# A change to a kernel

A Trainium2 kernel in raw Bass. Each change is traced through the code before it is run; then its result is given, and at the end why.

## The inputs

The reference program's inputs, by name, type and shape:

~~~text
L0_attn_a_x: float32 [4, 512, 128]
L0_attn_a_in_proj_w: float32 [256, 128]
L0_attn_a_conv_w: float32 [128, 8]
L0_attn_a_conv_b: float32 [128]
L0_attn_a_x_proj_w: float32 [40, 128]
L0_attn_a_dt_proj_w: float32 [128, 8]
L0_attn_a_dt_proj_b: float32 [128]
L0_attn_a_A_log: float32 [128, 16]
L0_attn_a_D_param: float32 [128]
L0_attn_a_out_proj_w: float32 [128, 128]
L0_attn_a_ln1_g: float32 [128]
L0_attn_a_ln1_b: float32 [128]
L0_attn_a_ln2_g: float32 [128]
L0_attn_a_ln2_b: float32 [128]
L0_attn_a_w1: float32 [512, 128]
L0_attn_a_b1: float32 [512]
L0_attn_a_w2: float32 [128, 512]
L0_attn_a_b2: float32 [128]
L0_attn_b_ln1_g: float32 [128]
L0_attn_b_ln1_b: float32 [128]
L0_attn_b_Wqkv: float32 [128, 384]
L0_attn_b_bqkv: float32 [384]
L0_attn_b_Wo: float32 [128, 128]
L0_attn_b_bo: float32 [128]
L0_attn_b_ln2_g: float32 [128]
L0_attn_b_ln2_b: float32 [128]
L0_attn_b_W1: float32 [128, 512]
L0_attn_b_b1: float32 [512]
L0_attn_b_W2: float32 [512, 128]
L0_attn_b_b2: float32 [128]
L0_ffn_gate_w: float32 [128, 24]
L0_ffn_gate_b: float32 [24]
L0_ffn_w1: float32 [24, 128, 512]
L0_ffn_b1: float32 [24, 512]
L0_ffn_w2: float32 [24, 512, 128]
L0_ffn_b2: float32 [24, 128]
~~~

## The kernel

This version passes the check below. Parts that the changes do not touch are left out, as marked.

~~~python
from contextlib import ExitStack
import numpy as np
import concourse.bass as bass
from concourse import mybir
P = 128
D = 128
NB = 4
T = 512
TT = T // P
NT = NB * TT
NS = 16
NCONV = 8
RANK = 8
FF = 512
FB = FF // P
NE = 24
# ... lines 17 to 19 left out
NH = 16
HD = 8
# ... lines 22 to 32 left out
LEAD = 4
# ... lines 34 to 40 left out
AX_X = mybir.AxisListType.X
class Core:
    def __init__(self, nc, ctx, io, out):
        self.nc, self.ctx, self.io, self.out = nc, ctx, io, out
        self.bank = ctx.enter_context(nc.psum_tensor("bank", [P, 8, T], F32))
# ... lines 46 to 49 left out
        self.ident = self.sb("ident", [P, P])
        self.identb = self.sb("identb", [P, P], BF16)
# ... lines 52 to 68 left out
    def sb(self, name, shape, dt=F32, ctx=None):
        return (ctx or self.ctx).enter_context(self.nc.sbuf_tensor(name, shape, dt))
    def sem(self, name, ctx=None):
        return (ctx or self.ctx).enter_context(self.nc.semaphore(name))
    def tiles(self, k):
        return self.bank[:, k, :].rearrange("p (t n) -> p t n", n=P)
class Stage:
    def __init__(self, core, tag):
        self.core, self.tag, self.ctx = core, tag, ExitStack()
        self.leading, self.sems = [], []
    def sb(self, name, shape, dt=F32):
        return self.core.sb(f"{self.tag}_{name}", shape, dt, self.ctx)
    def sem(self, name):
        s = self.core.sem(f"{self.tag}_{name}", self.ctx)
        self.sems.append(s)
        return s
# ... lines 85 to 106 left out
        self.st, self.tag = st, tag
    def sb(self, name, shape, dt=F32):
        return self.st.sb(f"{self.tag}_{name}", shape, dt)
    def sem(self, name):
        return self.st.sem(f"{self.tag}_{name}")
# ... lines 112 to 114 left out
    def __init__(self, st, name, of=None):
# ... lines 116 to 121 left out
        self.shift = st.sb(name + "_shift", [P, NT])
# ... lines 123 to 126 left out
        self.shift_ready = st.sem(name + "_shift_ready")
# ... lines 128 to 130 left out
def norm_stats(v, ln, src, b):
    tiles = range(b * TT, b * TT + TT)
# ... lines 133 to 162 left out
def keep_busy(pe, core, f, n, ident=None):
# ... lines 164 to 166 left out
def combine(v, core, added, b, layer):
    tiles = range(b * TT, b * TT + TT)
# ... lines 169 to 175 left out
class Experts:
    def __init__(self, core, st, layer, ln_in, room, banks=(2, 3)):
        self.core, self.layer, self.ln_in = core, layer, ln_in
        self.T_BANK, self.R_BANK = banks
        st = self.st = st.part(f"e{layer}")
        sb, sem, lead = st.sb, st.sem, st.lead
# ... lines 182 to 190 left out
        self.ones = sb("ones", [SLOT_TILES, P])
# ... lines 192 to 226 left out
        self.turned, self.xT_ready, self.score_ready, self.score_biased = \
# ... lines 228 to 252 left out
    def load_tables(self, sp):
        e, io = self, self.core.io
        sp.dma_start(e.gate_w[:], io["gate_w"]).then_inc(e.gate_in, 16)
        sp.dma_start(e.gate_b[:], io["gate_b"].partition_broadcast(P)).then_inc(e.gate_in, 16)
        for dst, name in ((e.iota_e, "iota_e"), (e.base_e, "base_e")):
            sp.dma_start(dst[:], io[name].partition_broadcast(P)).then_inc(e.tables_in, 16)
        for dst, name in ((e.below, "below"), (e.onesb, "onesb"), (e.spare, "spare"), (e.partition, "partition"),
                          (e.offset, "offset"), (e.ones, "ones")):
# ... lines 261 to 266 left out
        e, core = self, self.core
# ... lines 268 to 290 left out
    def send(self, g, b, k, tiles=range(TT)):
# ... lines 292 to 304 left out
        e, core = self, self.core
# ... lines 306 to 318 left out
        e, core = self, self.core
# ... lines 320 to 382 left out
        e, core, X, XF = self, self.core, self.core.X, self.core.XN
        bank, layer = core.bank, e.layer
# ... lines 385 to 455 left out
        e, core = self, self.core
# ... lines 457 to 464 left out
    def grade(self, pe, b):
        e, core = self, self.core
        pe.wait_ge(e.xT_ready, LEAD + b + 1)
        pe.wait_ge(e.place_ready, LEAD + b)
        for t in range(TT):
            mm = pe.matmul(core.bank[:, e.R_BANK, t * NE:t * NE + NE], e.xT[:, b % 2, t * P:t * P + P], e.gate_w[:],
                           start=True, stop=True)
        mm.then_inc(e.score_ready, 1)
    def rank(self, pe, b):
# ... lines 474 to 478 left out
        for t in range(1, TT):
            pe.matmul(out[:, t * NE:], e.onesb[:], flat(e.memberb[:, p, 0:TT - t, :]), start=False, stop=False,
                      skip_group_check=True)
# ... lines 482 to 485 left out
        pe.matmul(out.rearrange("p (t e) -> p t e", e=NE), e.onesb[:], e.carry[:, b, :].unsqueeze(1).to_broadcast([P, TT, NE]),
                  start=False, stop=True, skip_group_check=True).then_inc(e.rank_ready, 1)
    def tensor(self, pe):
        e, core = self, self.core
        bank = core.bank
# ... lines 491 to 502 left out
        def step(j, q):
            if e.has(j, 0, False):
                pe.wait_ge(core.slot_in[q], e.gathered + (j // AHEAD) * 16 + 16)
                pe.wait_ge(e.xsT_ready, LEAD + j - 1)
                pe.transpose(core.tiles(q % 2)[:, 0, :], e.xs[:, q, 0:D], core.ident[:]).then_inc(e.slot_turned, 1)
            if e.has(j, 1, False):
# ... lines 509 to 512 left out
                for f in range(FB):
                    mm = pe.matmul(core.tiles(2 + mp)[:, f, :], e.w1b[:, (q + 3) % 4, f * P:f * P + P],
                                   e.xsT[:, mp, :], start=True, stop=True)
                mm.then_inc(e.mm1_done, 1)
            if e.has(j, 2, False):
# ... lines 518 to 521 left out
                for f in range(FB):
                    mm = pe.matmul(core.tiles(4 + mp)[:, 0, :], e.hid[:, mp, f * P:f * P + P],
                                   core.w2all[:, bass.ds(x, 1), f, :].rearrange("p a n -> p (a n)"), start=(f == 0), stop=(f == FB - 1))
                mm.then_inc(e.mm2_done, 1)
        for j in range(SLOT_TILES + 2):
            step(j, j % AHEAD)
def mamba(core, st):
    nc, io, bank, X = core.nc, core.io, core.bank, core.X
# ... lines 530 to 537 left out
    w1 = st.sb("w1", [P, FF])
    b1 = st.sb("b1", [P, FB])
# ... lines 540 to 547 left out
    nothing = st.sb("nothing", [P, ZERO_ROWS * ROW])
# ... lines 549 to 569 left out
    YZ = DX
# ... lines 571 to 578 left out
    a_exp, a_ready = st.sem("a_exp"), st.sem("a_ready")
# ... lines 580 to 599 left out
    with nc.Block() as block:
        W_LOADS = 11
        @block.sync
        def _(sp):
            def load_x(b):
                sp.dma_start(X[:, b * TT:b * TT + TT, :], io["x"][b].rearrange("(t p) d -> p t d", p=P)).then_inc(x_in[b], 16)
            load_x(0)
            sp.dma_start(core.ident[:], io["ident"]).then_inc(core.consts_in, 16)
            load_x(1)
            sp.dma_start(vec[:], io["vec_a"]).then_inc(vec_in, 16)
            sp.dma_start(convw[:], io["conv_w"]).then_inc(vec_in, 16)
            sp.dma_start(win[:], io["in_proj_t"]).then_inc(win_in, 16)
            load_x(2)
            load_x(3)
            sp.dma_start(pick_s[:], io["pick"]).then_inc(pick_in, 16)
            sp.dma_start(a_neg[:], io["a_log"]).then_inc(alog_in, 16)
            sp.dma_start(wx[:, 0:RANK], io["x_proj_t"][:, 0:RANK]).then_inc(w_in, 16)
            for r in range(3):
                sp.dma_start(wx[:, RANK + 32 * r:RANK + 32 * r + 32],
                             io["x_proj_t"][:, RANK:RANK + 32]).then_inc(w_in, 16)
            sp.dma_start(wdt[:], io["dt_proj_t"]).then_inc(w_in, 16)
            sp.dma_start(wout[:], io["out_proj_t"]).then_inc(w_in, 16)
            sp.dma_start(w1[:], io["a_w1_t"]).then_inc(w_in, 16)
            sp.dma_start(b1[:], io["a_b1_t"]).then_inc(w_in, 16)
            sp.dma_start(w2[:], io["a_w2_t"].rearrange("(f p) n -> p f n", p=P)).then_inc(w_in, 16)
            sp.dma_start(b2[:], io["a_b2"].partition_broadcast(P)).then_inc(w_in, 16)
            sp.dma_start(core.identb[:], io["identb"]).then_inc(w_in, 16)
            for x in range(0, NE, LOAD_EXPERTS):
                sp.dma_start(core.w1all[:, x:x + LOAD_EXPERTS, :],
                             io["e_w1"][x:x + LOAD_EXPERTS].rearrange("e d f -> d e f")).then_inc(core.experts_in, 16)
# ... lines 630 to 643 left out
        def _(g):
# ... lines 645 to 653 left out
            for k in range(NB * NS):
                if on_pool(k + 2):
                    g.wait_ge(b_copied, pool_drives(k + 3))
                    g.tensor_tensor(dbx[3], dbx[3], DX[:, (k + 2) // NS, :],
                                    ALU.mult).then_inc(pool_dbx_ready, 1)
# ... lines 659 to 661 left out
                g.tensor_tensor(hc[:, k % 4, :], h[:, k % 2, :], c_sb[:, k % 2, :], ALU.mult).then_inc(hc_ready, 1)
# ... lines 663 to 665 left out
            g.wait_ge(w_in, 16 * W_LOADS)
# ... lines 667 to 699 left out
        def _(act):
# ... lines 701 to 703 left out
            def turned(b):
# ... lines 705 to 736 left out
            act.wait_ge(w_in, 16 * W_LOADS)
# ... lines 738 to 747 left out
            act.wait_ge(a_ready, 1)
# ... lines 749 to 764 left out
            def bend(b):
                act.wait_ge(ffn_ready, LEAD + b - 1)
                for f in range(FB):
                    act.wait_ge(h1_ready, LEAD + FB * b + f + 1)
                    act.activation(hT[b % 2][:, f, :], bank[:, 4 + f, :], ACT.Relu,
                                   bias=b1[:, f:f + 1]).then_inc(h1_relu, 1)
# ... lines 771 to 784 left out
        def _(v):
# ... lines 786 to 793 left out
            for j in range(PE_TAPS):
                v.tensor_scalar(taps[:, j, :], core.ident[:], convw[:, j:j + 1], None, ALU.mult).then_inc(taps_ready, 1)
            v.tensor_scalar(dskip[:], core.ident[:], vec[:, DSKIP:DSKIP + 1], None, ALU.mult).then_inc(taps_ready, 1)
# ... lines 797 to 811 left out
            def split(b):
# ... lines 813 to 817 left out
                v.tensor_tensor(rest[:], bank[0:96, 3, :], BC[:, b, :], ALU.subtract).then_inc(split_step, 1)
# ... lines 819 to 822 left out
                v.tensor_tensor(BC[64:96, b, :], rest[64:96, :], mid[64:96, :], ALU.subtract).then_inc(bc_split, 1)
# ... lines 824 to 837 left out
            v.tensor_scalar(a_neg[:], a_neg[:], -1.0, None, ALU.mult).then_inc(a_ready, 1)
# ... lines 839 to 842 left out
            v.scalar_tensor_tensor(out=EXPV, in0=DX[:], scalar=1.0, in1=EXPV,
                                   op0=ALU.subtract, op1=ALU.subtract).then_inc(delta_step, 1)
            v.wait_ge(delta_step, 1)
            v.wait_ge(relu_ready, LEAD + NB)
            v.tensor_tensor(RELU, RELU, EXPV, ALU.subtract).then_inc(delta_step, 1)
# ... lines 848 to 852 left out
            v.tensor_tensor(DX[:], DELTA[:], XC[:], ALU.mult).then_inc(dx_ready, 1)
            v.wait_ge(dx_ready, 1)
            def drive(k):
                v.wait_ge(b_ready, LEAD + k + 1)
                v.wait_ge(h_ready, LEAD + k - 3)
                v.tensor_tensor(dbx[k % 4], bank[:, 4 + k % 2, :], DX[:, k // NS, :], ALU.mult).then_inc(dbx_ready, 1)
            def scan(k):
# ... lines 860 to 865 left out
                v.tensor_tensor_scan(h[:, k % 2, :], decay[:, k % 2, :], dbx[k % 4],
                                     0.0, ALU.mult, ALU.add).then_inc(h_ready, 1)
            def gate(b):
                v.wait_ge(hc_summed, LEAD + NS * b + NS)
                v.tensor_tensor(YZ[:, b, :], bank[:, b % 2, :], SZ[:, b, :], ALU.mult).then_inc(yz_ready, 1)
# ... lines 871 to 920 left out
        def _(pe):
# ... lines 922 to 933 left out
            def convolve(b):
                pe.wait_ge(xpad_ready, LEAD + b + 1)
                pe.wait_ge(late_done, LEAD + b - 1)
                for j in range(PE_TAPS):
                    mm = pe.matmul(bank[:, b % 2, :], taps[:, j, :], xpad[b % 2][:, j:j + T],
                                   start=(j == 0), stop=(j == PE_TAPS - 1))
                mm.then_inc(conv_ready, 1)
# ... lines 941 to 961 left out
            pe.wait_ge(w_in, 16 * W_LOADS)
# ... lines 963 to 1005 left out
            for b in range(NB):
                pe.wait_ge(yz_ready, b + 1)
                for t in range(TT):
                    mm = pe.matmul(core.tiles(4 + b)[:, t, :], YZ[:, b, t * P:t * P + P], wout[:], start=True, stop=True)
                mm.then_inc(proj_ready, 1)
# ... lines 1011 to 1024 left out
            def feed_forward(b, tiles=range(TT)):
# ... lines 1026 to 1028 left out
                for t in tiles:
                    for f in range(FB):
                        mm = pe.matmul(core.tiles(p)[:, t, :], hT[p][:, f, t * P:t * P + P], w2[:, f, :],
                                       start=(f == 0), stop=(f == FB - 1))
                if TT - 1 in tiles:
                    mm.then_inc(ffn_ready, 1)
# ... lines 1035 to 1062 left out
def attention(core, st):
    nc, io, bank, X = core.nc, core.io, core.bank, core.X
    UNITS = NB * NH // 4
    ROWS = 6 * HD
# ... lines 1067 to 1071 left out
    stacks = nc.dram_tensor("stacks", (2, NB, NH, ROWS, T), BF16).ap()
# ... lines 1073 to 1079 left out
    wo = st.sb("wo", [P, D])
    bo, b2 = st.sb("bo", [P, D]), st.sb("b2", [P, D])
    w1, b1 = st.sb("w1", [P, FF]), st.sb("b1", [P, FB])
    w2 = st.sb("w2", [P, FB, D])
    hide = st.sb("hide", [P, 2, 2, P], BF16)
# ... lines 1085 to 1088 left out
    turned = st.sb("turned", [P, 2, T])
    uT = [turned[:, p, :] for p in range(2)]
    front = st.sb("front", [P, 5 * T])
    qk = front[:, 3 * T:].rearrange("p (x n) -> p x n", n=T)
    tabs = st.sb("tabs", [P, NE * D])
    hT = [core.work[:, NB * p:NB * p + NB, :] for p in range(2)]
# ... lines 1095 to 1105 stand in the diff
    token_major = lambda x: x.rearrange("p b (t d) -> p (b t) d", d=D)
    oT = turned[:, 0, :]
    rsum = st.sb("rsum", [P, TT, 4])
    XA = V
    spaces = [tabs[:, 0:4 * T].bitcast(BF16).rearrange("p (s n) -> p s n", n=T), hT[0][:].rearrange("p f n -> p (f n)").bitcast(BF16)
              .rearrange("p (s n) -> p s n", n=T)]
    QS, KS = ([spaces[q // 2][:, 4 * (q % 2) + 2 * x:4 * (q % 2) + 2 * x + 2, :] for q in range(4)] for x in range(2))
    parts = [front[:, 0:3 * T].bitcast(BF16).rearrange("p (i n) -> p i n", n=T), hT[0][:].rearrange("p f n -> p (f n)").bitcast(BF16)
# ... lines 1114 to 1120 stand in the diff
    un_turned, uT_ready, q_ready, k_ready = map(st.lead, ("un_turned", "uT_ready", "q_ready", "k_ready"))
    qk_ready, rot_ready, v_ready, v_kept = map(st.lead, ("qk_ready", "rot_ready", "v_ready", "v_kept"))
# ... lines 1123 to 1129 stand in the diff
    shift_hi, shift_ready = st.lead("shift_hi"), st.lead("shift_ready")
    shift_turned, low_ready = st.lead("shift_turned"), st.lead("low_ready")
    av_done = [st.lead(f"av_done{n}") for n in range(3)]
    oT_ready, oT_turned, rsum_ready, a_ready = map(st.lead, ("oT_ready", "oT_turned", "rsum_ready", "a_ready"))
    at_turned, aT_ready, proj_ready, xa_ready, xa_added = map(st.sem, ("at_turned", "aT_ready", "proj_ready", "xa_ready", "xa_added"))
    xa_turned, xaT_ready, h1_ready, h1_gelu = map(st.lead, ("xa_turned", "xaT_ready", "h1_ready", "h1_gelu"))
    ffn_ready, x_done, bias_added = st.lead("ffn_ready"), st.lead("x_done"), st.sem("bias_added")
    part_copied, rest_ready = [st.sem(f"part_copied{n}") for n in range(2)], st.sem("rest_ready")
# ... lines 1138 to 1144 stand in the diff
    pair_of = lambda u, n: (ROUNDS[len(PEAKS) * u + n], ROUNDS[len(PEAKS) * u + n] + 1)
    group = lambda a, n=ROWS: slice(64 * a, 64 * a + n)
    scores_of = lambda q, k: FIRST + 2 * ((q + k) % 2)
    def sweep(eng, prepare, step):
        prepare()
        for q in range(4):
            step(q, 0, q, 2, first=(q == 0))
        with eng.Fori(1, UNITS // 4 - 1) as i:
            for q in range(4):
                step(i * 4 + q, i, q, 2)
        for q in range(4):
# ... lines 1156 to 1162 stand in the diff
    room = dict(scratch=spare, w1b=spare, rows1=front[:, 0:NT * ROW], xT=turn_odd[:].rearrange("p a n -> p (a n)"), b2all=tabs[:],
                xs=v_tiles[:, 0:AHEAD * ROW], hid=v_tiles[:, AHEAD * ROW:], ysb=plain[:, 0:4 * D], xsT=plain[:, 4 * D:6 * D])
# ... lines 1165 to 1169 left out
    A_BANK, P_BANK, X_BANK = (0, 0, 0, 1), (1, 1, 1, 1), (0, 1, 0, 1)
    with nc.Block() as block:
        @block.sync
        def _(sp):
            for dst, name in ((vec, "vec_b"), (wqkv, "wqkv")):
                sp.dma_start(dst[:], io[name]).then_inc(qkv_in, 16)
# ... lines 1176 to 1183 stand in the diff
            sp.dma_start(w2[:], io["b_w2"].rearrange("(f p) n -> p f n", p=P)).then_inc(w_in, 16)
            e.load_tables(sp)
# ... lines 1186 to 1196 left out
            def load(u, q):
                for x, S in ((0, QS), (1, KS)):
                    src = flat[x, bass.ds(u * 4, 4)].rearrange("(a s) r n -> a r s n", a=2)
                    for a in range(2):
                        sp.dma_start(S[q][64 * a:64 * a + ROWS, :, :], src[a]).then_inc(unit_in[q], 16)
# ... lines 1202 to 1209 stand in the diff
            for x in range(2):
                for p in range(2):
# ... lines 1212 to 1222 stand in the diff
        @block.gpsimd
        def _(g):
            def times_cos(b):
# ... lines 1226 to 1228 left out
                for x in range(2):
                    g.wait_ge(rope_ready, LEAD + 2 * b + x - 3)
                    g.tensor_tensor(side[b % 2][:, x, :], qk[:, x, :], cos[:], ALU.mult).then_inc(cos_ready, 1)
# ... lines 1232 to 1240 left out
            norm_pool(g, core, ln_0, 1)
            times_cos(3)
# ... lines 1243 to 1249 stand in the diff
                g.memset(va[p][:, :, :, HD:HD + 1], 1.0).then_inc(va_set, 1)
            g.wait_ge(va_set, 4)
# ... lines 1252 to 1266 left out
            g.wait_ge(w_in, 16 * W_LOADS)
# ... lines 1268 to 1297 left out
            g.wait_ge(av_done[2], LEAD + UNITS - 2)
# ... lines 1299 to 1332 left out
        def _(act):
# ... lines 1334 to 1356 left out
            def keep_v(b):
                act.wait_ge(v_ready, LEAD + b + 1)
                act.activation(V[:, b * TT:b * TT + TT, :], core.tiles(6), ACT.Identity).then_inc(v_kept, 1)
# ... lines 1360 to 1387 left out
            def keep_shift(u, p):
                act.wait_ge(shift_turned, LEAD + u + 1)
                act.activation(low[p][:], low_turned, ACT.Identity).then_inc(low_ready, 1)
            def keep_output(u):
                act.wait_ge(av_done[2], LEAD + u + 1)
                act.wait_ge(oT_turned, LEAD + u)
                act.activation(oT[:], bank[:, 7, :], ACT.Identity).then_inc(oT_ready, 1)
# ... lines 1395 to 1401 left out
            def prepare():
                keep_shift(0, 0)
            def step(u, i, q, more, first=False):
                for k in range(STEPS):
                    act.wait_ge(scored, LEAD + STEPS * u + k + 1)
# ... lines 1407 to 1420 stand in the diff
            act.wait_ge(w_in, 16 * W_LOADS)
            def bend(b):
                act.wait_ge(ffn_ready, LEAD + b - 1)
                for f in range(FB):
                    act.wait_ge(h1_ready, LEAD + FB * b + f + 1)
                    act.activation(hT[b % 2][:, f, :], bank[:, H_BANK[f], :], ACT.Gelu,
                                   bias=b1[:, f:f + 1]).then_inc(h1_gelu, 1)
# ... lines 1428 to 1439 left out
        def _(v):
# ... lines 1441 to 1444 left out
            def times_sin(b):
                for x in range(2):
# ... lines 1447 to 1449 left out
                    v.tensor_tensor(turnedqk[b % 2][:, x, :], core.bank[:, ROT[x], :], sin[:], ALU.mult).then_inc(sin_ready, 1)
# ... lines 1451 to 1456 left out
            def take_first(b):
                for x in range(2):
                    t = turnedqk[b % 2][:, x, :]
                    v.wait_ge(part_copied[0], 2 * b + x + 1)
                    v.tensor_tensor(t, t, part[b % 2][x][0], ALU.subtract).then_inc(rest_ready, 1)
            def take_second(b):
                for x in range(2):
# ... lines 1464 to 1477 stand in the diff
            v.wait_ge(rope_in, 16 * 3)
            times_sin(0)
# ... lines 1480 to 1483 left out
                rotate(b)
                take_second(b - 1)
# ... lines 1486 to 1515 stand in the diff
                v.tensor_tensor(A[:, bass.ds(u // 4 * TT, TT), bass.ds(u % 4 * 32, 32)]
                                .rearrange("p t (h d) -> p t h d", d=HD), o[:, :, :, 0:HD],
                                rsum[:].unsqueeze(3).to_broadcast([P, TT, 4, HD]), ALU.mult).then_inc(a_ready, 1)
            def add_skip(b):
# ... lines 1520 to 1523 left out
                v.tensor_tensor(XA[:, t, :], core.tiles(P_BANK[b]), XB[:, t, :], ALU.add).then_inc(xa_ready, 1)
# ... lines 1525 to 1527 left out
            def scale_xa(b):
                v.wait_ge(ln_2.mean_var_ready, b * TT + TT)
                v.wait_ge(ln_2.rstd_ready, b + 1)
                for t in range(TT):
                    i = b * TT + t
                    v.tensor_scalar(UN2[b][:, t, :], XA[:, i, :], ln_2.mv[:, i, 0:1], ln_2.rs[:, i:i + 1],
# ... lines 1534 to 1546 stand in the diff
                if more == 0:
                    add_skip(2)
                    measure_xa(2)
                    scale_xa(1)
                if not first:
                    normalise(u - 1)
                if more == 1:
                    add_skip(1)
                    measure_xa(1)
                    scale_xa(0)
# ... lines 1557 to 1564 stand in the diff
            def finish(b):
                v.wait_ge(xa_added, b + 1)
                v.wait_ge(ffn_ready, LEAD + b + 1)
                v.tensor_tensor(X[:, b * TT:b * TT + TT, :], X[:, b * TT:b * TT + TT, :], core.tiles(b % 2),
# ... lines 1569 to 1589 left out
        def _(pe):
            def turn_un(b):
                pe.wait_ge(ln_1.normed, b * TT + TT)
                for t in range(TT):
                    tr = pe.transpose(core.tiles(UN_BANK[b])[:, t, :], UN[:, b * TT + t, :], core.ident[:])
# ... lines 1595 to 1598 left out
            for b in range(NB):
# ... lines 1600 to 1606 left out
                for t in range(TT):
                    mm = pe.matmul(core.tiles(6)[:, t, :], uT[b % 2][:, t * P:t * P + P], wqkv[:, 2 * D:],
                                   start=True, stop=True)
                mm.then_inc(v_ready, 1)
# ... lines 1611 to 1614 left out
                for x in range(2):
                    pe.wait_ge(sin_ready, LEAD + 2 * b + x - 1)
                    pe.wait_ge(qk_ready, LEAD + 2 * b + x + 1)
# ... lines 1618 to 1627 stand in the diff
                    for h in range(2):
# ... lines 1629 to 1652 stand in the diff
                first_peaks(0, 0)
                pe.wait_ge(qk_ready, LEAD + 2 * NB)
                pe.wait_ge(sin_ready, LEAD + 2 * NB)
                pe.wait_ge(v_kept, LEAD + NB)
                for n in range(1, len(PEAKS)):
                    first_peaks(0, n)
                    keep_busy(pe, core, 7, 1, core.identb)
                pe.wait_ge(unit_in[1], 64)
                first_peaks(1, 0)
                turn_shift(0, 0)
                for n in range(1, len(PEAKS)):
                    first_peaks(1, n)
                    if n < 3:
                        keep_busy(pe, core, 7, 1, core.identb)
# ... lines 1667 to 1677 stand in the diff
                pe.wait_ge(exp_ready, LEAD + STEPS * u + k - 1)
                if k < 2:
                    mm = score(q, f, k, 0, 0)
                elif k < 4:
                    score(q, f, k - 2, 3, 0)
                    mm = score(q, f, k - 2, 1, P)
                else:
                    score(q, f, 0, 2, 0)
                    mm = score(q, f, 1, 2, 2 * P)
                mm.then_inc(scored, 1)
            def outputs(p, kt):
                w = T - kt * P
                for j in range(4):
                    a, s = j // 2, j % 2
                    k, col = ((s, 0), (2 + s, P), (4, 2 * P * s), (2 + s, 0))[kt]
                    mm = pe.matmul(bank[32 * j:32 * j + 32, 7, kt * P:], va[p][:, kt, j, :], prob[k][:, a, col:col + w],
                                   start=(kt == 0), stop=(kt == 2), skip_group_check=True)
                return mm
            def last_outputs(u, p):
                pe.wait_ge(cleared, LEAD + STEPS * u + 5)
                outputs(p, 2).then_inc(av_done[2], 1)
# ... lines 1699 to 1705 stand in the diff
                    pe.wait_ge(peak_read, LEAD + NP * UNITS)
                pe.wait_ge(a_ready, LEAD + 4 * b + 4)
                pe.wait_ge(aT_ready, b)
                for t in range(TT):
                    tr = pe.transpose(core.tiles(A_BANK[b])[:, t, :], A[:, b * TT + t, :], core.ident[:])
                tr.then_inc(at_turned, 1)
            def project_a(b):
                pe.wait_ge(aT_ready, b + 1)
                pe.wait_ge(xa_ready, b)
                for t in range(TT):
                    mm = pe.matmul(core.tiles(P_BANK[b])[:, t, :], aT[b][:, t * P:t * P + P], wo[:], start=True, stop=True)
                mm.then_inc(proj_ready, 1)
            def turn_xa(b):
# ... lines 1719 to 1722 left out
                for t in range(TT):
                    tr = pe.transpose(core.tiles(X_BANK[b])[:, t, :], UN2[b][:, t, :], core.ident[:])
# ... lines 1725 to 1771 stand in the diff
                for f in range(FB):
                    pe.wait_ge(h1_gelu, LEAD + FB * b + f - FB + 1)
                    pe.matmul(bank[:, H_BANK[f], :], w1[:, f * P:f * P + P], row(UT, b),
                              start=True, stop=True).then_inc(h1_ready, 1)
            def feed_forward(b, tiles=range(TT)):
# ... lines 1777 to 1779 left out
                for t in tiles:
                    for f in range(FB):
                        mm = pe.matmul(core.tiles(p)[:, t, :], hT[p][:, f, t * P:t * P + P], w2[:, f, :],
                                       start=(f == 0), stop=(f == FB - 1))
                if TT - 1 in tiles:
                    mm.then_inc(ffn_ready, 1)
            early, late = range(TT // 2), range(TT // 2, TT)
            last_outputs(UNITS - 1, 1)
            hidden(0)
            pe.wait_ge(a_ready, LEAD + UNITS - 1)
            turn_output(UNITS - 1)
# ... lines 1791 to 1818 left out
def build(nc, io, out):
    with ExitStack() as ctx:
        core = Core(nc, ctx, io, out)
        st = Stage(core, "m")
# ... lines 1823 to 1825 left out
        st = Stage(core, "t")
        with st.ctx:
            attention(core, st)
def constants():
    bf16 = mybir.dt.np(BF16)
    line = lambda x: np.ascontiguousarray(x, dtype=np.float32).reshape(-1)
    tile = np.arange(SLOT_TILES)
    inverse = (np.float32(1.0) / np.float32(10000.0) ** (np.arange(0, HD, 2, dtype=np.float32) / np.float32(HD))).astype(np.float32)
    angle = np.tile(np.arange(T, dtype=np.float32)[None, :] * np.tile(inverse, 2)[:, None], (NH, 1))
    swap = np.zeros((HD, HD), np.float32)
    for d in range(HD // 2):
        swap[d + HD // 2, d] = -1.0
# ... lines 1838 to 1851 stand in the diff
                numbers=(P * np.arange(TOPK * NT)[None, :] + np.arange(P)[:, None]).astype(np.float32),
                partition=np.arange(P, dtype=np.float32)[:, None],
                spare=(P * (TOPK * NT + np.arange(SLOT_TILES))[None, :] + np.arange(P)[:, None]).astype(np.float32),
                below=np.triu(np.ones((P, P)), 1).astype(bf16),
                onesb=np.ones((P, P), bf16))
def layout(i):
    a = {k: np.asarray(v) for k, v in i.items()}
    A, B, E = "L0_attn_a_", "L0_attn_b_", "L0_ffn_"
    col = lambda x: x.reshape(-1, P).T
    return dict(
        x=a[A + "x"], in_proj_t=a[A + "in_proj_w"].T, conv_w=a[A + "conv_w"],
        vec_a=np.stack([a[A + n] for n in ("ln1_g", "ln1_b", "conv_b", "dt_proj_b", "D_param", "ln2_g", "ln2_b")], 1),
        x_proj_t=a[A + "x_proj_w"].T, dt_proj_t=a[A + "dt_proj_w"].T, a_log=a[A + "A_log"],
        out_proj_t=a[A + "out_proj_w"].T, a_w1_t=a[A + "w1"].T, a_b1_t=col(a[A + "b1"]),
        a_w2_t=a[A + "w2"].T, a_b2=a[A + "b2"],
        vec_b=np.stack([a[B + n] for n in ("ln1_g", "ln1_b", "ln2_g", "ln2_b")] +
                       [a[B + "bqkv"][0:D], a[B + "bqkv"][D:2 * D]], 1),
        wqkv=a[B + "Wqkv"], bv=a[B + "bqkv"][2 * D:], wo=a[B + "Wo"], bo=a[B + "bo"],
        b_w1=a[B + "W1"], b_b1_t=col(a[B + "b1"]), b_w2=a[B + "W2"], b_b2=a[B + "b2"],
        gate_w=a[E + "gate_w"], gate_b=a[E + "gate_b"], e_w1=a[E + "w1"], e_w2=a[E + "w2"],
        e_b1_t=a[E + "b1"].reshape(NE * FB, P).T, e_b2=a[E + "b2"].reshape(-1),
    )
def kernel(**inputs):
# ... lines 1875 to 1878 left out
    io = {k: nc.dram_tensor(f"in_{k}", v.shape, mybir.dt.from_np(v.dtype), kind="ExternalInput").ap()
# ... lines 1880 to 1884 left out
~~~

## The check

Each version is built for the chip and then run in the instruction-level simulator with its race detector on. The run must end, and the outputs must be finite and agree with the reference within bounds. A version can fail by a data race, a semaphore race, a deadlock, NaN or inf, wrong values, a read of memory that it has not written, or a refusal by the build. The simulator fills memory that was never written with NaN and refuses most reads of bytes that still belong to an earlier tile.

## Change 1, to the kernel above

~~~diff
--- before.py
+++ after.py
@@ -1095,11 +1095,13 @@
     ropes = A[:].rearrange("p (b t) d -> p b (t d)", t=TT)
     side, turnedqk = ([x[:, 2 * i:2 * i + 2, :] for x in (ropes, hT[1])] for i in range(2))
     va = [tabs[:, (4 + p) * T:(5 + p) * T].rearrange("p (t h c) -> p t h c", h=4, c=32) for p in range(2)]
-    peak = [st.sb(f"peak{p}", [P, TT, 2, 2]) for p in range(2)]
-    shift = [st.sb(f"shift{p}", [P, TT, 2, 64], BF16) for p in range(2)]
-    low = [turned[:, 1, p * T // 2:(p + 1) * T // 2].bitcast(BF16) for p in range(2)]
-    low_turned = bank[:, 6, 0:T // 2].bitcast(BF16)
-    spread = st.sb("spread", [P, 4, P], BF16)
+    peak = [st.sb(f"peak{p}", [P, 2, 2, TT]) for p in range(2)]
+    shift = [st.sb(f"shift{p}", [P, 2, 2, 2, TT], BF16) for p in range(2)]
+    SHIFTS = 8 * TT
+    low = [st.sb(f"low{p}", [SHIFTS, P], BF16) for p in range(2)]
+    low_turned = bank[0:SHIFTS, 6, T - P // 2:].bitcast(BF16)
+    shifts = nc.dram_tensor("shifts", (2, SHIFTS, P), BF16).ap()
+    shift_rows = shifts.rearrange("p (r s t) n -> p r s (t n)", s=2, t=TT)
     UN = core.UN
     un_halves = UN[:].rearrange("p t d -> p (t d)").rearrange("p (k a n) -> p k a n", k=2, a=2)
     prob = [un_halves[:, 0], un_halves[:, 1], hT[1][:, 0:2, :], hT[1][:, 2:4, :], turn_odd[:]]
@@ -1114,7 +1116,7 @@
              .rearrange("p (i n) -> p i n", n=T)]
     part = [[[parts[p][:, 3 * x + i, :] for i in range(3)] for x in range(2)] for p in range(2)]
     qkv_in, rope_in, w_in = st.sem("qkv_in"), st.sem("rope_in"), st.sem("w_in")
-    low_set, va_set = st.sem("low_set"), st.sem("va_set")
+    va_set = st.sem("va_set")
     ln_0, ln_2, ln_next = (Norm(st, n) for n in ("ln_0", "ln_2", "ln_next"))
     ln_1 = Norm(st, "ln_1", of=ln_0)
     added = [st.sem("first_added"), st.sem("second_added")]
@@ -1123,7 +1125,8 @@
     cos_ready, sin_ready, rope_ready = map(st.lead, ("cos_ready", "sin_ready", "rope_ready"))
     part_ready = [st.sem(f"part_ready{x}") for x in range(2)]
     part_out = [[st.sem(f"part_out{x}_{p}") for p in range(2)] for x in range(2)]
-    unit_in = [st.sem(f"unit_in{q}") for q in range(4)]
+    unit_in, shift_in = ([st.sem(f"{n}{q}") for q in range(4)] for n in ("unit_in", "shift_in"))
+    ends_in, shift_out = st.sem("ends_in"), [st.sem(f"shift_out{p}") for p in range(2)]
     va_ready = st.lead("va_ready")
     peak_scored, peak_read = st.lead("peak_scored"), st.lead("peak_read")
     scored, exp_ready, cleared = map(st.lead, ("scored", "exp_ready", "cleared"))
@@ -1138,7 +1141,11 @@
     PEAKS = [(3, (0,)), (3, (1,)), (2, (0,)), (2, (1,)), (1, (0, 1)), (0, (0, 1))]
     NP = 2 * len(PEAKS)
     STEPS = 5
-    ACROSS, FIRST, LAST = (0, 1), 2, 4
+    FIRST, LAST = 2, 4
+    HALVES = ((2, 0), (0, 1), (0, 0), (2, 1), (1, 1), (1, 0), (3, 0), (4, 1), (4, 0), (3, 1), (5, 1), (5, 0))
+    home = lambda n, a: 6 if n in (2, 3) else a
+    homes = [home(*x) for x in HALVES]
+    freed_by = lambda i: max(j for j in range(i - NP, i) if homes[j] == homes[i])
     ROUNDS = (0, 2, 4, 0, 2, 4, 0, 2, 4, 2, 4, 0)
     read_before = lambda r: max([i + 1 for i in range(r) if ROUNDS[i] == ROUNDS[r]], default=0)
     read_of = lambda f: max(i + 1 for i in range(len(ROUNDS)) if ROUNDS[i] == f)
@@ -1156,7 +1163,7 @@
             step(UNITS - 4 + q, UNITS // 4 - 1, q, min(2, 3 - q))
     def after(i, q, n):
         return i + (q + n) // 4, (q + n) % 4
-    W_LOADS = 8
+    W_LOADS = 7
     UT = A[:].rearrange("p (b t) d -> p b (t d)", t=TT)
     plain = A[:].rearrange("p t d -> p (t d)")
     spare = UN[:].rearrange("p t d -> p (t d)")
@@ -1176,8 +1183,7 @@
             sp.dma_start(bv[:], io["bv"].partition_broadcast(P)).then_inc(qkv_in, 16)
             for dst, name in ((rot, "rot"), (cos, "cos"), (sin, "sin")):
                 sp.dma_start(dst[:], io[name]).then_inc(rope_in, 16)
-            for dst, name in ((hide, "hide"), (spread, "spread"),
-                              (wo, "wo"), (w1, "b_w1"), (b1, "b_b1_t")):
+            for dst, name in ((hide, "hide"), (wo, "wo"), (w1, "b_w1"), (b1, "b_b1_t")):
                 sp.dma_start(dst[:], io[name]).then_inc(w_in, 16)
             for dst, name in ((bo, "bo"), (b2, "b_b2")):
                 sp.dma_start(dst[:], io[name].partition_broadcast(P)).then_inc(w_in, 16)
@@ -1202,8 +1208,21 @@
             keep(0, 0)
             for x in range(2):
                 sp.wait_ge(part_out[x][0], 16 * PLACED)
+            def load_ends(q):
+                for a in range(2):
+                    sp.dma_start(KS[q][64 * a + ROWS:64 * a + ROWS + 2, :, :], io["ends"]).then_inc(ends_in, 16)
+            def load_shift(u, i, q):
+                sp.wait_ge(low_ready, LEAD + u + 1)
+                p = q % 2
+                sp.dma_start(shifts[p], low[p][:]).then_inc(shift_out[p], 16)
+                sp.wait_ge(shift_out[p], 16 * (i * 2 + q // 2 + 1))
+                for a in range(2):
+                    r = 64 * a + ROWS
+                    sp.dma_start(QS[q][r:r + 2, :, :], shift_rows[p][2 * a:2 * a + 2]).then_inc(shift_in[q], 16)
             load(0, 0)
             load(1, 1)
+            load_ends(0)
+            load_ends(1)
             keep(1, 1)
             keep(2, 0)
             keep(3, 1)
@@ -1212,11 +1231,17 @@
                     sp.wait_ge(part_out[x][p], 16 * PLACED * 2)
             load(2, 2)
             load(3, 3)
+            load_ends(2)
+            load_ends(3)
+            load_shift(0, 0, 0)
             with sp.Fori(0, UNITS // 4 - 1) as i:
                 for q in range(4):
                     u = i * 4 + q
+                    load_shift(u + 1, *after(i, q, 1))
                     sp.wait_ge(scored, LEAD + STEPS * u + STEPS)
                     load(u + 4, q)
+            for q in range(1, 4):
+                load_shift(UNITS - 4 + q, UNITS // 4 - 1, q)
             sp.wait_ge(xa_turned, LEAD + NB)
             e.load_bias(sp)
             e.sync(sp)
@@ -1243,7 +1268,6 @@
             norm_pool(g, core, ln_0, 2)
             norm_pool(g, core, ln_0, 3)
             for p in range(2):
-                g.memset(shift[p][:], 0.0).then_inc(low_set, 1)
                 g.memset(va[p][:], 0.0).then_inc(va_set, 1)
             g.wait_ge(va_set, 2)
             for p in range(2):
@@ -1407,14 +1431,14 @@
                     act.wait_ge(av_done[k // 2], LEAD + u)
                     f = scores_of(q, k)
                     act.activation(prob[k], bank[:, f:f + 2, :], ACT.Exp, scale=SCALE).then_inc(exp_ready, 1)
-                    if k == 1 and not first:
+                    if k == 0 and more:
+                        keep_shift(u + 1, 1 - q % 2)
+                    if k == 0 and not first:
                         keep_output(u - 1)
                     if more == 1 and k % 2 == 0:
                         turned_a(k // 2)
                     if more == 0 and k in (1, 3, 4):
                         turned_xa((1, 3, 4).index(k))
-                if more:
-                    keep_shift(u + 1, 1 - q % 2)
             sweep(act, prepare, step)
             keep_output(UNITS - 1)
             act.preload_act_table(ACT.Gelu)
@@ -1464,14 +1488,20 @@
                     v.wait_ge(part_copied[1], 2 * b + x + 1)
                     v.tensor_tensor(part[b % 2][x][2], turnedqk[b % 2][:, x, :], part[b % 2][x][1],
                                     ALU.subtract).then_inc(part_ready[x], 1)
-            def read_peaks(u, p, n, across=ACROSS):
+            def read_half(p, n, a, f):
                 qt, ss = PEAKS[n]
                 w = (qt + 1) * P
+                v.tensor_reduce(peak[p][:, a, ss[0]:ss[-1] + 1, qt],
+                                bank[:, f, 0:len(ss) * w].rearrange("p (j n) -> p j n", n=w),
+                                AX_X, ALU.max).then_inc(peak_read, 1)
+            def read_first(u, n):
                 for a in range(2):
                     v.wait_ge(peak_scored, LEAD + NP * u + 2 * n + a + 1)
-                    v.tensor_reduce(peak[p][:, qt, a, ss[0]:ss[-1] + 1],
-                                    bank[:, across[a], 0:len(ss) * w].rearrange("p (j n) -> p j n", n=w),
-                                    AX_X, ALU.max).then_inc(peak_read, 1)
+                    read_half(u, n, a, pair_of(u, n)[a])
+            def read_peaks(u, p, halves):
+                for i in halves:
+                    v.wait_ge(peak_scored, LEAD + NP * u + i + 1)
+                    read_half(p, *HALVES[i], homes[i])
             for b in range(NB):
                 join(b)
             v.wait_ge(qkv_in, 16 * 3)
@@ -1486,30 +1516,29 @@
             times_sin(NB - 1)
             take_first(NB - 2)
             rotate(NB - 1)
-            read_peaks(0, 0, 0, pair_of(0, 0))
+            read_first(0, 0)
             take_second(NB - 2)
-            read_peaks(0, 0, 1, pair_of(0, 1))
+            read_first(0, 1)
             take_first(NB - 1)
-            read_peaks(0, 0, 2, pair_of(0, 2))
+            read_first(0, 2)
             take_second(NB - 1)
-            v.wait_ge(low_set, 2)
             def split_peaks(u, p):
                 v.wait_ge(peak_read, LEAD + NP * u + NP)
                 apart(v, core)
-                v.tensor_scalar(shift[p][:, :, :, 0:2], peak[p][:], -1.0, None, ALU.mult).then_inc(shift_hi, 1)
+                v.tensor_scalar(shift[p][:, :, 0, :, :], peak[p][:], -1.0, None, ALU.mult).then_inc(shift_hi, 1)
                 v.wait_ge(shift_hi, LEAD + u + 1)
                 apart(v, core)
-                v.scalar_tensor_tensor(out=shift[p][:, :, :, 32:34], in0=peak[p][:], scalar=-1.0,
-                                       in1=shift[p][:, :, :, 0:2], op0=ALU.mult, op1=ALU.subtract).then_inc(shift_ready, 1)
+                v.scalar_tensor_tensor(out=shift[p][:, :, 1, :, :], in0=peak[p][:], scalar=-1.0,
+                                       in1=shift[p][:, :, 0, :, :], op0=ALU.mult, op1=ALU.subtract).then_inc(shift_ready, 1)
             def prepare():
                 for n in range(3, len(PEAKS)):
-                    read_peaks(0, 0, n, pair_of(0, n))
+                    read_first(0, n)
                 split_peaks(0, 0)
                 for n in range(len(PEAKS)):
-                    read_peaks(1, 1, n, pair_of(1, n))
+                    read_first(1, n)
             def normalise(u):
                 v.wait_ge(oT_turned, LEAD + u + 1)
-                o = core.tiles(6).rearrange("p t (h c) -> p t h c", c=32)
+                o = core.tiles(7).rearrange("p t (h c) -> p t h c", c=32)
                 v.reciprocal(rsum[:], o[:, :, :, HD]).then_inc(rsum_ready, 1)
                 v.wait_ge(rsum_ready, LEAD + u + 1)
                 apart(v, core)
@@ -1534,13 +1563,10 @@
                                     ALU.subtract, ALU.mult).then_inc(ln_2.normed, 1)
             def step(u, i, q, more, first=False):
                 p = q % 2
-                if more > 1:
-                    read_peaks(u + 2, p, 0)
                 if more:
                     split_peaks(u + 1, 1 - p)
                 if more > 1:
-                    for n in range(1, 4):
-                        read_peaks(u + 2, p, n)
+                    read_peaks(u + 2, p, range(6))
                 if more == 1:
                     add_skip(0)
                     measure_xa(0)
@@ -1557,8 +1583,7 @@
                 if more == 0:
                     scale_xa(2)
                 if more > 1:
-                    for n in range(4, len(PEAKS)):
-                        read_peaks(u + 2, p, n)
+                    read_peaks(u + 2, p, range(6, NP))
             sweep(v, prepare, step)
             normalise(UNITS - 1)
             e.number_rows(v)
@@ -1618,10 +1643,10 @@
                     pe.matmul(bank[:, ROT[x], :], rot[:], qk[:, x, :], start=True, stop=True).then_inc(rot_ready, 1)
             pe.wait_ge(w_in, 16 * W_LOADS)
             pe.wait_ge(uT_ready, LEAD + NB)
-            def cross(u, q, n, a, across):
+            def cross(q, n, a, f):
                 qt, ss = PEAKS[n]
                 w = (qt + 1) * P
-                out = [bank[:, across[a], i * w:i * w + w] for i in range(len(ss))]
+                out = [bank[:, f, i * w:i * w + w] for i in range(len(ss))]
                 for i, s in enumerate(ss):
                     pe.matmul(out[i], QS[q][group(a), s, qt * P:qt * P + P], KS[q][group(a), s, 0:w],
                               start=True, stop=False, skip_group_check=True)
@@ -1629,24 +1654,19 @@
                         mm = pe.matmul(out[i][:, qt * P:], hide[group(a, 64), 0, h, :], hide[group(a, 64), 1, h, :],
                                        start=False, stop=(h == 1), skip_group_check=True)
                 mm.then_inc(peak_scored, 1)
-            def peaks(u, q, n):
-                for a in range(2):
-                    pe.wait_ge(peak_read, LEAD + NP * u + 2 * n - 1 + a)
-                    cross(u, q, n, a, ACROSS)
+            def peaks(u, q, i):
+                pe.wait_ge(peak_read, LEAD + NP * u + freed_by(i) + 1)
+                cross(q, *HALVES[i], homes[i])
             def first_peaks(u, n):
                 seen = read_before(len(PEAKS) * u + n)
                 for a in range(2):
                     if seen:
                         pe.wait_ge(peak_read, LEAD + 2 * seen - 1 + a)
-                    cross(u, u, n, a, pair_of(u, n))
+                    cross(u, n, a, pair_of(u, n)[a])
             def turn_shift(u, p):
                 pe.wait_ge(shift_ready, LEAD + u + 1)
-                pe.wait_ge(a_ready, LEAD + u - 1)
                 apart(pe, core)
-                for t in range(TT):
-                    mm = pe.transpose(low_turned[:, t * P:t * P + P], shift[p][:, t, :, :].rearrange("p a n -> p (a n)"),
-                                      core.identb[:])
-                mm.then_inc(shift_turned, 1)
+                pe.transpose(low_turned, shift[p][:].rearrange("p a h s t -> p (a h s t)"), core.identb[:]).then_inc(shift_turned, 1)
             def prepare():
                 keep_busy(pe, core, 2, 4)
                 pe.wait_ge(unit_in[0], 64)
@@ -1667,11 +1687,8 @@
             def score(q, f, s, kt, col):
                 w = T - kt * P
                 for a in range(2):
-                    pe.matmul(bank[:, f + a, col:col + w], KS[q][group(a), s, kt * P:kt * P + P],
-                              QS[q][group(a), s, kt * P:], start=True, stop=False, skip_group_check=True)
-                for a in range(2):
-                    mm = pe.matmul(bank[:, f + a, col:col + w], spread[group(a, 34), 2 * a + s, :],
-                                   low[q % 2][group(a, 34), kt * P:], start=False, stop=True, skip_group_check=True)
+                    mm = pe.matmul(bank[:, f + a, col:col + w], KS[q][group(a, ROWS + 2), s, kt * P:kt * P + P],
+                                   QS[q][group(a, ROWS + 2), s, kt * P:], start=True, stop=True, skip_group_check=True)
                 return mm
             def scores(u, q, k):
                 f = scores_of(q, k)
@@ -1699,7 +1716,7 @@
             def turn_output(u):
                 pe.wait_ge(oT_ready, LEAD + u + 1)
                 for t in range(TT):
-                    mm = pe.transpose(core.tiles(6)[:, t, :], oT[:, t * P:t * P + P], core.ident[:])
+                    mm = pe.transpose(core.tiles(7)[:, t, :], oT[:, t * P:t * P + P], core.ident[:])
                 mm.then_inc(oT_turned, 1)
             def turn_a(b):
                 if b == 0:
@@ -1725,47 +1742,56 @@
                 tr.then_inc(xa_turned, 1)
             def step(u, i, q, more, first=False):
                 p, (i2, q2) = q % 2, after(i, q, 2)
-                def coming_peaks(n):
+                def coming_peaks(*halves):
                     if more > 1:
-                        peaks(u + 2, q2, n)
-                    elif more == 1 and n < 5:
+                        for i in halves:
+                            peaks(u + 2, q2, i)
+                def tail(n):
+                    if more == 1 and n < 5:
                         (turn_a, project_a)[n % 2](n // 2)
                     elif more == 0 and n == 0:
                         project_a(2)
                     elif more == 0 and n in (1, 2, 5):
                         turn_xa((1, 2, 5).index(n))
-                pe.wait_ge(low_ready, LEAD + u + 1)
-                if first:
-                    pe.wait_ge(peak_read, LEAD + 2 * read_of(FIRST))
-                scores(u, q, 0)
                 if more > 1:
                     pe.wait_ge(unit_in[q2], 64 * (i2 + 1))
-                coming_peaks(0)
                 if first:
-                    pe.wait_ge(peak_read, LEAD + 2 * read_of(LAST))
-                scores(u, q, 1)
+                    pe.wait_ge(ends_in, 16 * 8)
+                    pe.wait_ge(peak_read, LEAD + 2 * NP)
+                coming_peaks(0, 1)
+                pe.wait_ge(shift_in[q], 32 * (i + 1))
+                scores(u, q, 0)
+                tail(0)
+                coming_peaks(2)
+                if more:
+                    turn_shift(u + 1, 1 - p)
                 if not first:
                     last_outputs(u - 1, 1 - p)
-                coming_peaks(1)
+                tail(1)
+                coming_peaks(3, 4)
+                scores(u, q, 1)
+                coming_peaks(5)
                 scores(u, q, 2)
+                tail(2)
+                if not first:
+                    turn_output(u - 1)
+                coming_peaks(6, 7)
                 scores(u, q, 3)
-                coming_peaks(2)
+                coming_peaks(8)
                 pe.wait_ge(va_ready, LEAD + u + 1)
                 pe.wait_ge(cleared, LEAD + STEPS * u + 2)
                 if not first:
-                    pe.wait_ge(oT_ready, LEAD + u)
+                    pe.wait_ge(a_ready, LEAD + u)
                 outputs(p, 0).then_inc(av_done[0], 1)
-                coming_peaks(3)
-                if not first:
-                    turn_output(u - 1)
+                tail(3)
+                coming_peaks(9, 10)
                 scores(u, q, 4)
-                coming_peaks(4)
+                tail(4)
+                coming_peaks(11)
                 pe.wait_ge(cleared, LEAD + STEPS * u + 4)
                 outputs(p, 1)
-                if more:
-                    turn_shift(u + 1, 1 - p)
                 outputs(p, 3).then_inc(av_done[1], 1)
-                coming_peaks(5)
+                tail(5)
             sweep(pe, prepare, step)
             def hidden(b):
                 pe.wait_ge(xaT_ready, LEAD + b + 1)
@@ -1838,14 +1864,11 @@
         swap[d, d + HD // 2] = 1.0
     later = np.triu(np.full((P, P), FAR, np.float32), 1)
     eye = np.eye(P, dtype=np.float32)
-    spread = np.zeros((P, 4, P), np.float32)
-    for j in range(4):
-        spread[[64 * (j // 2) + j % 2, 64 * (j // 2) + 32 + j % 2], j, :] = 1.0
     split = lambda x: np.tile(x.reshape(2, 64, P).transpose(1, 0, 2), (2, 1, 1))
     hide = np.stack([split(eye), split(later)], 1)
     return dict(cos=np.cos(angle), sin=np.sin(angle), rot=np.kron(np.eye(NH, dtype=np.float32), swap),
                 hide=hide.astype(bf16),
-                spread=spread.astype(bf16), ident=eye, identb=eye.astype(bf16),
+                ends=np.ones((2, 2, T), bf16), ident=eye, identb=eye.astype(bf16),
                 pick=np.tile(np.eye(32, dtype=np.float32), (3, 1)),
                 iota_e=line(np.arange(NE)), base_e=line(REGION * np.arange(NE)), ones=np.ones((SLOT_TILES, P), np.float32),
                 offset=np.stack([0 * tile, P * tile, -P * tile], 1).astype(np.float32),
~~~

### Trace

1. The hunks in order.
- Buffers: `peak` becomes [P,2,2,TT], `shift` [P,2,2,2,TT] bf16, `low` an SBUF [32,P] bf16 pair. `low_turned` moves to partitions 0:32, fp32 columns 448:512 of bank 6. DRAM `shifts` (2,32,128) is new and `spread` goes.
- `low_set` goes; `shift_in[4]`, `ends_in`, `shift_out[2]` come.
- `HALVES`, `homes`, `freed_by` replace `ACROSS`.
- `W_LOADS` 8 to 7; the `spread` load is removed.
- SP: `load_ends` writes rows 48:50 and 112:114 of `KS[q]`; `load_shift` bounces `low` through DRAM into the same rows of `QS[q]`.
- Pool: the `shift` memset goes.
- ACT: `keep_shift` and `keep_output` move to k == 0.
- DVE: `read_half`, `read_first`, new `read_peaks`; new `shift` slices; `normalise` reads bank 7; step reordered.
- PE: `cross` takes a bank; one transpose in `turn_shift`, without its `a_ready` wait; `score` is one 50-row matmul per group; `turn_output` writes bank 7; step reordered.
- `constants`: `ends` replaces `spread`.

2. Counts. Loads on `w_in`: hide, wo, w1, b1, bo, b2, w2 = 7, matching `W_LOADS`. `ends_in`: 4 calls × 2 DMAs × 16 = 128 = `16 * 8`. `shift_in[q]`: two DMAs per call, 32 per use, waited as `32 * (i + 1)`. `shift_out[p]`: u=0 waits 16, u=1 (q=1) 16 on p=1, u=2 32, u=3 32, u=4 (i=1, q=0) 48, u=15 16·(6+1+1)=128, the eighth use of p=1. Each use is waited by SP before the next is issued, so one increment alone meets each wait.

3. Layout. `shift` flattens as (a h s t) = 32 columns; the transpose gives 32 rows of 128. `shift_rows` splits rows as (r s t) with r=(a,h), so `[2a:2a+2]` is [2 (hi, lo), 2 (s), 512], the shape of `QS[q][r:r+2]`. With `ends` all ones, the extra two contraction rows add hi+lo = −peak per query column. Both halves of `shift` are written whole, so the dropped memset leaves nothing unwritten. All four qt and both s of `peak` are covered by `PEAKS`; `HALVES` holds all twelve (n,a). Groups 0:50 and 64:114 start at 0 and 64 and write banks f and f+1.

4. Peak banks. homes = [6,0,1,6,1,0,6,1,0,6,1,0]. `freed_by`: 0→−3, 1→−1, 2→−2, 3→0, 4→2, 5→1, 6→3, 7→4, 8→5, 9→6, 10→7, 11→8. Each cross waits for the read of the last user of its bank. For u+2=2 the waits are at most `LEAD + 24`, which `first` also waits. The bank-6 crosses have qt=2, one s, w=384: columns 0:384, disjoint from 448:512.

5. Bank 6, second tenant. Do `turn_shift` and `keep_shift` meet the peak traffic in bank 6, partitions 0:32?
- PE order in step u: crosses 0, 1, `scores(u,q,0)`, cross 2, `turn_shift(u+1)`, `last_outputs`, crosses 3, 4.
- DVE order in step u: `split_peaks(u+1)`, then halves 0..5.
- `turn_shift` waits only `shift_ready >= LEAD + u + 2`, raised by `split_peaks(u+1)`, which comes before the DVE read of half 0. That read (bank 6, columns 0:384, all partitions) waits `peak_scored >= LEAD + 12(u+2) + 1`.
- PE's earlier waits in the step: cross 1 needs `peak_read >= LEAD + 12(u+2)`, cross 2 one less. Neither covers half 0, which is count 12(u+2)+1. So the PE write into bank 6 is unordered against the DVE read of bank 6.
- For u=0: PE writes cross 0, waits `shift_in[0]`, scores, then waits `shift_ready >= LEAD + 2`. DVE raises it and its very next instruction is the 384-column read of half 0, already released. Both start on the same event.

6. The ACT read. `keep_shift(u+1)` waits `shift_turned` only and reads bank 6, partitions 0:32. Meanwhile PE proceeds to cross 3, which waits `peak_read` for half 0 and nothing from ACT; `low_ready` is now waited only by SP. `scores(u,q,1)` waits `exp_ready >= LEAD + 5u`, an exp of the previous unit, and comes after cross 3 anyway. So ACT's read is unordered against the PE write of cross 3 and against the DVE reads of halves 0 and 3, all in bank 6, quadrant 0. The Trainium skill, "PSUM — Partial Sum Buffer", states that two engines on one bank × quadrant collide even at disjoint columns and even read against read, and that guarding goes by bank, not address. This is a bank conflict on every step with `more > 1`, from u=0. Before the change bank 6 held no peaks, and `a_ready` separated its two tenants.

7. Same bytes of `low_turned`. `turn_shift(u+2)` in step u+1 follows `pe.wait_ge(shift_in[q], ...)` for unit u+1, which follows the SP wait on `low_ready >= LEAD + u + 2`, the ACT read. The overwrite is ordered. In `prepare`, `turn_shift(0,0)` follows the `v_kept` wait, so V in bank 6 is already copied out.

8. `low[p]` reuse. `keep_shift(u+1)` overwrites the buffer the DMA of unit u−1 read. ACT waits `scored` of step u, after PE's `shift_in` wait for unit u−1 in step u−1, after SP's `shift_out` wait. Ordered. DRAM `shifts[p]`: the store for u+2 needs `low_ready` u+3, from ACT in step u+1, after PE saw `shift_in` of unit u, the completion of its readers. Closed.

9. `QS[q]` rows 48:50. `load_shift(u+1)` overwrites rows read by the scores of unit u−3; SP has waited `scored >= LEAD + 5(u−1) + 5` in the prior trip, which covers them. q=2,3 live in `hT[0]`, aliased with `parts[1]`; `load_ends(2)`, `(3)` follow the `part_out` waits. The `tabs` rows for `load_ends(0)` sit beside `load(0,0)` with the same preceding waits; earlier users of those bytes lie in omitted lines.

10. Bank 7. `turn_output(u−1)` waits `oT_ready >= LEAD + u`, the ACT read of bank 7. `normalise(u−1)` waits `oT_turned`. `outputs(p,0)` waits `a_ready >= LEAD + u`, the end of `normalise(u−1)`, itself after `oT_ready`. `oT` reuse keeps its `oT_turned` wait. The `keep_busy` calls on 7 in `prepare` are ahead of all this.

11. Deadlock search, step u. ACT exp0 needs `scored` 5u+1 and `av_done[0]` of u−1: available. `keep_shift(u+1)` needs `turn_shift`, which needs DVE's split, needing reads from step u−1. `keep_output(u−1)` needs `last_outputs`, right after. `scores(u,q,2)` needs exp0. `turn_output` needs `keep_output`. DVE `normalise` comes after halves 0..5, all issued before `turn_output`; cross 6 waits half 3, cross 7 half 4, cross 8 half 5, all before `normalise`; crosses 9–11 come after `outputs(p,0)`. `shift_in` for u+1 needs SP past `scored` of step u−1. For u=0, `ends_in` 128 needs the `keep` calls and `part_out`, whose bodies are omitted; DVE raises the last `part_ready` before its sweep. No cycle shows. In the tail, u=14: `turn_a(0)` waits `peak_read` complete and `a_ready >= LEAD + 4`; `tail(2)` needs `xa_ready`-free waits; `tail(3)` needs `add_skip(0)`, ahead of `normalise`. Those resolve.

12. Weighing. Counts, layout, same-byte reuse and liveness close. The open fault is bank 6, quadrant 0: `turn_shift` against the DVE read of half 0, and `keep_shift` against cross 3 and the DVE reads, with no semaphore between them, first in step u=0. The columns are disjoint, so the forecast rests on the bank rule being enforced by the race detector; the forecast is a data race as a PSUM bank conflict.

Verdict before the run: it fails with a data race (chance of passing: 17 in 100).

### Result

The version failed with a data race.

~~~text
PsumBankConflict: PSUM bank conflict (core 0): PE WRITE(bank) and the earlier Activation READ(bank) both use PSUM bank 6, partitions 0-31, and nothing orders them: the earlier instruction is Activation instruction #501 and engine PE is only synchronized with Activation instructions through #484.
Prior Instruction I-10793 : ACT Activation wait:S[t_shift_turned]>=5 out=[dt.bfloat16@t_low0_set:[[128, 32], [1, 128]]] in=[dt.bfloat16@bank_set+7040:[[8192, 32], [1, 128]], 0, 1, 0] func=ActivationFunctionType.Identity  update:S[t_low_ready]++1
Current Instruction I-15246 :  PE Matmult wait:S[t_peak_read]>=26 out=[dt.float32@bank_set+3072:[[4096, 128], [1, 384]]] in=[dt.bfloat16@work_set+1024:[[8192, 48], [1, 384]], dt.bfloat16@work_set+256:[[8192, 48], [1, 128]]] start_tensor_calc=True stop_tensor_calc=False tile_size=(64, 128) tile_position=(0, 0) 
~~~

## Trying a fix

PE's write of bank 6 (`t_peak_read` >= 26) is unordered with ACT's earlier read through `bank_set+7040` into `t_low0_set`, `keep_shift(0, 0)`. Half 0 of unit 2 waits LEAD + 24 - 3 + 1 = 26, so this is the first cross of step 0, a neighbour of the cases in trace steps 5 and 6. The change set it off with `home`, which puts halves 0, 3, 6 and 9 in bank 6, and by dropping the opening wait on `low_ready`; `shift_in` comes after `coming_peaks(0, 1)`. Two more gaps remain in steps with `more > 1`: `turn_shift` against the DVE read of half 0, and half 3 against `keep_shift(u + 1)`. A repair must hand the bank over at all three points. Waits in PE's step keep the banks and the order; one inside `turn_shift` would also hit `prepare`.

~~~diff
--- before.py
+++ after.py
@@ -1757,4 +1757,5 @@
                     pe.wait_ge(unit_in[q2], 64 * (i2 + 1))
                 if first:
+                    pe.wait_ge(low_ready, LEAD + 1)
                     pe.wait_ge(ends_in, 16 * 8)
                     pe.wait_ge(peak_read, LEAD + 2 * NP)
@@ -1764,4 +1765,6 @@
                 tail(0)
                 coming_peaks(2)
+                if more > 1:
+                    pe.wait_ge(peak_read, LEAD + NP * (u + 2) + 1)
                 if more:
                     turn_shift(u + 1, 1 - p)
@@ -1769,4 +1772,6 @@
                     last_outputs(u - 1, 1 - p)
                 tail(1)
+                if more > 1:
+                    pe.wait_ge(low_ready, LEAD + u + 2)
                 coming_peaks(3, 4)
                 scores(u, q, 1)
~~~

Bank 6 now passes from the DVE read of half 0 to the transpose, to ACT's copy, to half 3, and the next step's half 0 inherits that order; step 0 waits for the first copy. No cycle appears: half 0 and the transpose are issued before PE waits for their readers, and ACT needs only `scores(u, q, 0)` and `last_outputs` by then. The risk is a hidden second fault, likely around bank 7 or the tail in left-out lines. Chance of passing: 72 in 100.

The patched version passed the check.

The run confirms that the three waits give bank 6 an order that the check accepts; it was not run on a chip, and no wait was tested alone. They cure the fault and keep the layout, the banks and the order of the change. PE gives up running past ACT's copy to half 3, past the read of half 0 to `turn_shift` and, in step 0, past ACT's first copy to half 0. The forecast's "ACT needs only `scores(u, q, 0)` and `last_outputs`" is false: `keep_shift` needs `turn_shift`, and stands before `keep_output`.

## Why change 1 failed

The rule is from the Trainium skill, "PSUM — Partial Sum Buffer": two engines on one bank × quadrant collide even at disjoint columns. Before the change, `pe.wait_ge(low_ready, LEAD + u + 1)` opened each PE step, and bank 6 held no peaks in the sweep; `freed_by` counts DVE reads only. On a chip an overlap gives status 1004 and wrong reads; whether this pair overlaps in time is not run.

The trace in hindsight. Steps 5 and 6 found the bank, the engines and the missing waits, but step 6 named a later pair, `keep_shift(u+1)` against cross 3; the message reports `keep_shift(0, 0)` against cross 0. The patched version waits at all of these places.

Step 4 is false in three points. The list of homes begins 6, 1, 0, not 6, 0, 1, so `freed_by(i)` is i − 3 throughout, and step 5 has the waits of crosses 1 and 2 swapped. "Each cross waits for the read of the last user of its bank": cross 0 of unit 2 does not wait for `keep_shift(0, 0)`. "at most `LEAD + 24`" holds for crosses 0 to 2; cross 11 waits `LEAD + 33`.

Step 6's "`a_ready` separated its two tenants" covers one direction; `low_ready` ordered `turn_output` after `keep_shift`. Step 5's "Both start on the same event" was a guess; steps 9 and 11 leaned on left-out lines. The result settles step 12's doubt: disjoint columns are reported.

To carry over. When a change puts a second tenant into spare columns of a PSUM bank, order every pair of engines on that bank × quadrant, including accesses left over from `prepare` against the first loop step. A wait computed from one reader's count, such as the one from `freed_by`, does not by itself cover another engine's read.
